# A change to a kernel

A Trainium2 kernel in raw Bass. Each change is traced through the code before it is run; then its result is given, and at the end why.

## The kernel

This version passes the check below. Parts that the changes do not touch are left out, as marked.

~~~python
import concourse.bass as bass
from concourse import mybir
from contextlib import ExitStack
ds = bass.ds
f32 = mybir.dt.float32
bf16 = mybir.dt.bfloat16
i32 = mybir.dt.int32
u32 = mybir.dt.uint32
ALU = mybir.AluOpType
ACT = mybir.ActivationFunctionType
AX = mybir.AxisListType
P = 128
B, C, WID = 8, 128, 32
HW = WID * WID
NT = HW // P
DG, TAPS = 4, 9
CG = C // DG
NOFF = 2 * DG * TAPS
PITCH = WID + 2
PADN = 1280
BASE = 2 * PITCH + 2
CORNER = (0, 1, PITCH, PITCH + 1)
FRONT = 40
TROWS = PADN + FRONT
HEADS = 8
NODES = B * HW
HI = NODES // P
M = NODES
E = 524288
EXP, HF, PAY, RES = 4, 16, 20, 24
NPOS = 66 * 8192
PCOLS = NPOS // P
ROW = 64
ROWBITS = 6
NCH = NPOS // (P * ROW)
NGRP = NODES // 512
NEG = -1e30
E_UNIT, E_CH = 8, 32
E_NU = E_CH // E_UNIT
C_CH, C_GK = 27, 8
C_NCH = -(-E // P // C_CH)
C_GRP = C_NCH // C_GK
C_GC = C_CH * C_GK
C_COLS = C_NCH * C_CH
C_HALVES = C_NCH * E_UNIT // E_CH // 2
class Chain:
    def __init__(self,eng,sem,per=0): self.eng,self.sem,self.per,self.n,self.base=eng,sem,per,0,0
    def body(self,i): self.base=i*self.per; self.n=0
    def end(self): assert self.n==self.per,(self.n,self.per)
    def mark(self,ins): self.n+=1; return ins.then_inc(self.sem,1)
    def sync(self): self.eng.wait_ge(self.sem,self.base+self.n)
    def __call__(self,ins): self.mark(ins); self.sync()
def conv_phase(nc,A,table,x_all,idx_all,w4_all,wdT,ident,dbg=None):
    with ExitStack() as ctx:
        sb=lambda n,s,d: ctx.enter_context(nc.sbuf_tensor(n,s,d))
        pb=lambda n,s,d: ctx.enter_context(nc.psum_tensor(n,s,d))
        sem=lambda n: ctx.enter_context(nc.semaphore("c_"+n))
        w1n=sb("w1n",[P,C*TAPS],f32); w2n=sb("w2n",[NOFF,C*TAPS],f32); wdn=sb("wdn",[P,C*TAPS],f32)
        w1T=sb("w1T",[P,TAPS,P],f32); w2T=sb("w2T",[P,TAPS,NOFF],f32)
        b1=sb("b1c",[P,1],f32); b2=sb("b2c",[P,NOFF],f32)
        gavg=sb("gavg",[P,P],f32)
        bst=sb("bst",[P,B,2,6],f32); mv=sb("mv",[P,B,2],f32)
        mean=sb("mean",[P,B],f32); rstd=sb("rstd",[P,B],f32); dev=sb("dev",[P,B],f32)
        xpad=sb("xpad",[P,2,PADN],f32); hpad=sb("hpad",[P,2,PADN],f32)
        off=sb("off",[NOFF,2,512],f32)
        Fs=sb("Fs",[P,2,10,P],f32)
        pxi=sb("pxi",[P,NT],i32); pyx=sb("pyx",[P,NT,2],f32); yi=sb("yi",[P,NT],i32); xi=sb("xi",[P,NT],i32)
        kyx=sb("kyx",[P,DG*TAPS,2],f32); kyi=sb("kyi",[P,TAPS],i32); kxi=sb("kxi",[P,TAPS],i32)
        gbase=sb("gbase",[P,DG],i32); gbf=sb("gbf",[P,DG],f32)
        basec=sb("basec",[P,NT,NOFF],f32)
        pos=sb("posyx",[P,NT,NOFF],f32); fli=sb("fli",[P,NT,NOFF],i32); fl=sb("fl",[P,NT,NOFF],f32); gt=sb("gt",[P,NT,NOFF],f32)
        whi=sb("whi",[P,NT,NOFF],f32); wlo=sb("wlo",[P,NT,NOFF],f32)
        ixf=sb("ixf",[P,NT,DG*TAPS],f32)
        tp=[pb(f"tp{i}",[P,4,P],f32) for i in range(3)]
        st_ps=pb("st_ps",[P,B],f32)
        c1=[pb(f"c1_{i}",[P,512],f32) for i in range(2)]
        c2=[pb(f"c2_{i}",[P,4,NOFF],f32) for i in range(2)]
        s_const=sem("const"); s_x=sem("x"); s_w=sem("w"); s_b=sem("b"); s_wt=sem("wt"); s_wt_ev=sem("wt_ev")
        s_mean=sem("mean_in"); s_gm=sem("group_mean"); s_var=sem("var_in"); s_gv=sem("group_var"); s_sq=sem("sqrt")
        s_pad=sem("padded"); s_zero=sem("zeroed"); s_c1=sem("conv1_done"); s_h=sem("hidden_ready"); s_c2=sem("conv2_done")
        ztile=sb("ztile",[P,FRONT*DG],f32); s_edge=sem("table_edges")
        s_off=sem("offsets_out"); s_ot=sem("offsets_transposed")
        s_c2r=sem("conv2_read"); s_F=sem("pixels_transposed"); s_Fe=sem("pixels_ready"); s_T=[sem(f"table_written{i}") for i in range(2)]
        s_ch=sem("dve_chain"); s_lp=sem("dve_loop_chain"); s_xfree=sem("xpad_free"); s_base=sem("base_ready"); s_pc=sem("pool_chain")
        T5=table.rearrange("(b rg) (j c) -> b rg j c",b=B,j=4)
        block=ctx.enter_context(nc.Block())
        @block.sync
        def _(sp):
            for b in range(B):
                sp.dma_start(x_all[:,b,:],A['x'][b].rearrange("c h w -> c (h w)")).then_inc(s_x,16)
            sp.dma_start(w1n[:,:],A['L0_conv_w1'].rearrange("o c a b -> o (c a b)")).then_inc(s_w,16)
            sp.dma_start(w2n[:,:],A['L0_conv_w2'].rearrange("o c a b -> o (c a b)")).then_inc(s_w,16)
            sp.dma_start(wdn[:,:],A['L0_conv_wd'].rearrange("o c a b -> o (c a b)")).then_inc(s_w,16)
            sp.dma_start(b1[:,:],A['L0_conv_b1'].rearrange("(p a) -> p a",a=1)).then_inc(s_b,16)
            sp.dma_start(b2[:,:],A['L0_conv_b2'].rearrange("(a n) -> a n",a=1).to_broadcast([P,NOFF])).then_inc(s_b,16)
            sp.wait_ge(s_zero,1)
            for b in range(B):
                for r0 in (0,PADN):
                    sp.dma_start(table[(b*TROWS+r0)*DG:(b*TROWS+r0+FRONT)*DG,:].rearrange("r c -> (r c)").rearrange("(p n) -> p n",p=P),ztile[:,:]).then_inc(s_edge,16)
            sp.wait_ge(s_edge,16*2*B)
            with sp.Fori(0,B//2) as it:
                for q in range(2):
                    b=it*2+q
                    sp.wait_ge(s_Fe,3*b+6)
                    for j in range(4):
                        o=FRONT-CORNER[j]
                        sp.dma_start(T5[ds(b,1),o*DG:(o+PADN)*DG,j,:].rearrange("b (p rg) c -> (b p) rg c",p=P),
                                     Fs[:,q].rearrange("p r (g c) -> p (r g) c",g=DG)).then_inc(s_T[q],16)
            for q in range(2): sp.wait_ge(s_T[q],16*4*B//2)
        @block.gpsimd
        def _(pool):
            pc=Chain(pool,s_pc)
            pc.mark(nc.gpsimd.memset(ident[:,:],0.0)); pc.mark(nc.gpsimd.memset(gavg[:,:],0.25))
            pc(nc.gpsimd.iota(pxi[:,:],pattern=[[P,NT]],base=0,channel_multiplier=1))
            nc.gpsimd.iota(kyi[:,:],pattern=[[1,3],[0,3]],base=-1,channel_multiplier=0)
            nc.gpsimd.iota(kxi[:,:],pattern=[[0,3],[1,3]],base=-1,channel_multiplier=0)
            nc.gpsimd.iota(gbase[:,:],pattern=[[1,DG]],base=DG*(BASE+FRONT),channel_multiplier=0).then_inc(s_const,1)
            nc.gpsimd.affine_select(out=ident[:,:],in_=ident[:,:],compare_op=ALU.not_equal,fill=1.0,base=0,pattern=[[-1,P]],channel_multiplier=1)
            pc(nc.gpsimd.affine_select(out=gavg[:,:],in_=gavg[:,:],compare_op=ALU.is_ge,fill=0.0,base=0,pattern=[[-4,32],[0,4]],channel_multiplier=1))
            nc.gpsimd.affine_select(out=gavg[:,:],in_=gavg[:,:],compare_op=ALU.is_ge,fill=0.0,base=3,pattern=[[4,32],[0,4]],channel_multiplier=-1).then_inc(s_const,1)
        def trs():
            for t in range(TAPS): yield w1n[:,t::TAPS],w1T[:,t,:],P
            for t in range(TAPS): yield w2n[:,t::TAPS],w2T[:,t,:],NOFF
            for t in range(TAPS): yield wdn[:,t::TAPS],wdT[:,t,:],P
        @block.tensor
        def _(pe):
            pe.wait_ge(s_const,2); pe.wait_ge(s_w,48)
            for n,(src,dst,m) in enumerate(trs()):
                if n>=3: pe.wait_ge(s_wt_ev,n-2)
                nc.tensor.transpose(tp[n%3][:,0,0:m],src,ident[0:m,0:m]).then_inc(s_wt,1)
            pe.wait_ge(s_mean,1)
            nc.tensor.matmul(st_ps[:,:],gavg[:,:],mean[:,:],start=True,stop=True).then_inc(s_gm,1)
            pe.wait_ge(s_var,1)
            nc.tensor.matmul(st_ps[:,:],gavg[:,:],dev[:,:],start=True,stop=True).then_inc(s_gv,1)
            pe.wait_ge(s_wt_ev,27)
            pe.sem_inc(s_c1,4); pe.sem_inc(s_F,6); pe.sem_inc(s_c2,4); pe.sem_inc(s_ot,2)
            with pe.Fori(0,B//2) as it:
                for q in range(2):
                    b=it*2+q
                    pe.wait_ge(s_pad,b+1)
                    xv=xpad[:,q]
                    for r in range(3):
                        nt=min(4,10-4*r)
                        pe.wait_ge(s_Fe,3*b+r)
                        for k in range(nt):
                            last=nc.tensor.transpose(tp[r][:,k,:],xv[:,4*r+k::PADN//P],ident[:,:])
                        last.then_inc(s_F,1)
                    for h in range(2):
                        pe.wait_ge(s_off,b*2+h+1)
                        for t in range(TAPS):
                            o=BASE+(16*h+t//3-1)*PITCH+t%3-1
                            last=nc.tensor.matmul(c1[h][:,:],w1T[:,t,:],xv[:,o:o+16*PITCH].rearrange("p (r w) -> p r w",w=PITCH)[:,:,0:WID],start=(t==0),stop=(t==TAPS-1))
                        last.then_inc(s_c1,1)
                    hv=hpad[:,q]
                    pe.wait_ge(s_h,b*2+4)
                    for h in range(2):
                        pe.wait_ge(s_off,b*2+h+1)
                        for t in range(TAPS):
                            o=BASE+(16*h+t//3-1)*PITCH+t%3-1
                            last=nc.tensor.matmul(c1[h][0:NOFF,:],w2T[:,t,:],hv[:,o:o+16*PITCH].rearrange("p (r w) -> p r w",w=PITCH)[:,:,0:WID],start=(t==0),stop=(t==TAPS-1))
                        last.then_inc(s_c2,1)
                    for m in range(NT):
                        if m%4==0:
                            pe.wait_ge(s_off,b*2+m//4+3)
                            pe.wait_ge(s_c2r,b*2+m//4+1)
                        last=nc.tensor.transpose(c2[m//4][:,m%4,:],off[0:NOFF,m//4,(m%4)*P:(m%4+1)*P],ident[0:NOFF,0:NOFF])
                        if m%4==3: last.then_inc(s_ot,1)
        @block.scalar
        def _(act):
            for n,(src,dst,m) in enumerate(trs()):
                act.wait_ge(s_wt,n+1)
                nc.scalar.copy(dst,tp[n%3][:,0,0:m]).then_inc(s_wt_ev,1)
            act.wait_ge(s_var,2)
            nc.scalar.activation(rstd[:,:],rstd[:,:],ACT.Sqrt).then_inc(s_sq,1)
            act.sem_inc(s_Fe,3); act.sem_inc(s_h,2); act.sem_inc(s_off,2)
            act.wait_ge(s_b,32); act.wait_ge(s_zero,1)
            with act.Fori(0,B//2) as it:
                for q in range(2):
                    b=it*2+q
                    act.wait_ge(s_T[q],it*64)
                    for r in range(3):
                        nt=min(4,10-4*r)
                        act.wait_ge(s_F,b*3+r+7)
                        nc.scalar.activation(Fs[:,q,4*r:4*r+nt,:],tp[r][:,0:nt,:],ACT.Identity).then_inc(s_Fe,1)
                    for h in range(2):
                        act.wait_ge(s_c1,b*2+h+5)
                        act.wait_ge(s_c2,b*2+1)
                        o=BASE+16*h*PITCH
                        nc.scalar.activation(hpad[:,q,o:o+16*PITCH].rearrange("p (r w) -> p r w",w=PITCH)[:,:,0:WID],
                            c1[h][:,:].rearrange("p (r w) -> p r w",w=WID),ACT.Identity,bias=b1[:,0:1]).then_inc(s_h,1)
                    for h in range(2):
                        act.wait_ge(s_c2,b*2+h+5)
                        act.wait_ge(s_ot,b*2+h+1)
                        nc.scalar.activation(off[:,h,:],c1[h][0:NOFF,:],ACT.Identity).then_inc(s_off,1)
        @block.vector
        def _(dve):
            ch=Chain(dve,s_ch)
            nc.vector.memset(xpad[:,:,:],0.0)
            ch.mark(nc.vector.memset(ztile[:,:],0.0))
            ch(nc.vector.memset(hpad[:,:,:],0.0))
            dve.sem_inc(s_zero,1)
            ch.mark(nc.vector.memset(idx_all[:,B*NT*36:],0))
            dve.wait_ge(s_const,2)
            nc.vector.tensor_single_scalar(yi[:,:],pxi[:,:],5,op=ALU.logical_shift_right)
            ch(nc.vector.tensor_single_scalar(xi[:,:],pxi[:,:],31,op=ALU.bitwise_and))
            nc.vector.tensor_copy(pyx[:,:,0],yi[:,:])
            nc.vector.tensor_copy(pyx[:,:,1],xi[:,:])
            nc.vector.tensor_copy(gbf[:,:],gbase[:,:])
            kv=kyx[:,:,:].rearrange("p (g k) two -> p g k two",g=DG)
            nc.vector.tensor_copy(kv[:,:,:,0],kyi[:,:].unsqueeze(1).to_broadcast([P,DG,TAPS]))
            ch(nc.vector.tensor_copy(kv[:,:,:,1],kxi[:,:].unsqueeze(1).to_broadcast([P,DG,TAPS])))
            bv=basec[:,:,:].rearrange("p m (k two) -> p m k two",two=2)
            ch(nc.vector.tensor_tensor(bv,pyx[:,:,:].unsqueeze(2).to_broadcast([P,NT,DG*TAPS,2]),kyx[:,:,:].unsqueeze(1).to_broadcast([P,NT,DG*TAPS,2]),ALU.add))
            dve.wait_ge(s_b,32)
            ch(nc.vector.tensor_tensor(basec[:,:,:],basec[:,:,:],b2[:,:].unsqueeze(1).to_broadcast([P,NT,NOFF]),ALU.add))
            dve.wait_ge(s_x,16*B)
            for b in range(B):
                for h in range(2):
                    last=nc.vector.bn_stats(bst[:,b,h,:],x_all[:,b,h*512:(h+1)*512])
            ch(last)
            for b in range(B): last=nc.vector.bn_aggr(mv[:,b,:],bst[:,b,:,:])
            ch(last)
            nc.vector.tensor_copy(mean[:,:],mv[:,:,0]).then_inc(s_mean,1)
            dve.wait_ge(s_gm,1)
            dve.wait_ge(s_mean,1)
            ch(nc.vector.tensor_copy(mean[:,:],st_ps[:,:]))
            ch(nc.vector.tensor_sub(dev[:,:],mv[:,:,0],mean[:,:]))
            ch(nc.vector.tensor_mul(dev[:,:],dev[:,:],dev[:,:]))
            nc.vector.tensor_add(dev[:,:],dev[:,:],mv[:,:,1]).then_inc(s_var,1)
            dve.wait_ge(s_gv,1)
            nc.vector.tensor_scalar_add(rstd[:,:],st_ps[:,:],1e-5).then_inc(s_var,1)
            dve.wait_ge(s_sq,1)
            ch(nc.vector.reciprocal(rstd[:,:],rstd[:,:]))
            dve.sem_inc(s_c2r,2)
            lc=Chain(dve,s_lp,2*LK)
            with dve.Fori(0,B//2) as it:
                lc.body(it)
                for q in range(2):
                    b=it*2+q
                    def normalize(b,q):
                        nc.vector.tensor_scalar(xpad[:,q,BASE:BASE+WID*PITCH].rearrange("p (r w) -> p r w",w=PITCH)[:,:,0:WID],
                            x_all[:,ds(b,1),:].rearrange("p a (r w) -> p (a r) w",w=WID),mean[:,ds(b,1)],rstd[:,ds(b,1)],ALU.subtract,ALU.mult).then_inc(s_pad,1)
# ... lines 243 to 269 left out
LK=32
def compact_phase(nc,A,srclist,seg,res_d,car_d,comp,lim,ident):
    edges=A['L1_ffn_edge_index']
    with ExitStack() as ctx:
        sb=lambda n,s,d: ctx.enter_context(nc.sbuf_tensor(n,s,d))
        pb=lambda n,s,d: ctx.enter_context(nc.psum_tensor(n,s,d))
        sem=lambda n: ctx.enter_context(nc.semaphore("k_"+n))
# ... lines 277 to 281 left out
        V=sb("edge_values",[P,4,C_COLS],bf16)
        incl=sb("k_incl",[P,C_GC],f32); si=sb("k_si",[P,3,C_GC],i32); slot_lo=sb("slot_lo",[P,C_COLS],bf16); slot_hi=sb("slot_hi",[P,C_COLS],bf16)
        vtot=sb("kept",[P,C_NCH],f32); vm=sb("most_kept",[P,1],f32); vmi=sb("most_kept_i",[P,2],i32)
        OS=sb("slot_onehot",[P,2,C_CH,P],bf16); KH=sb("slot_tile",[P,2,C_CH,8],bf16); R=sb("spread",[P,2,C_CH,4,8],bf16)
        pt=pb("k_prefix",[P,2,C_GC],f32); cb=[pb(f"k_slots{i}",[P,4,8],f32) for i in range(2)]
# ... lines 287 to 292 left out
        def _(sp):
            sp.wait_ge(s_z,1)
            for row,t in ((1,dst),(0,src)):
                sp.dma_start(t[:,0:E//P],edges[row].rearrange("(p c) -> p c",p=P)).then_inc(s_ld,16)
            z=zeros[:,:].bitcast(f32)
            sp.dma_start(srclist.rearrange("(p j) one -> p (j one)",p=P),zeros[:,:]).then_inc(s_cl,16)
            sp.dma_start(car_d.rearrange("(p j) k -> p (j k)",p=P),z[:,0:NCH*2*PAY]).then_inc(s_cl,16)
            with sp.Fori(0,5) as k:
                sp.dma_start(seg.rearrange("(p j) c -> p (j c)",p=P)[:,ds(k*PCOLS,PCOLS)],z).then_inc(s_cl,16)
            with sp.Fori(0,RES) as k:
                sp.dma_start(res_d.rearrange("(p j) c -> p (j c)",p=P)[:,ds(k*PCOLS,PCOLS)],z).then_inc(s_cl,16)
            sp.wait_ge(s_cl,16*(7+RES))
        compv=comp[:,:,:,:].rearrange("p v u n -> p v (u n)")
        def n_iters(eng):
            eng.wait_ge(s_lim,1)
            return eng.value_load(lim[0:1,0:1],min_val=C_HALVES,max_val=4*C_HALVES)
        def slot_onehots(eng,it,k,c0,c1):
            return eng.tensor_tensor(OS[:,k%2,c0:c1],slot_lo[:,ds(it*C_GC+k*C_CH+c0,c1-c0)].unsqueeze(2).to_broadcast([P,c1-c0,P]),io_b[:,:].unsqueeze(1).to_broadcast([P,c1-c0,P]),ALU.is_equal)
        @block.gpsimd
        def _(pool):
# ... lines 313 to 316 left out
            iters=n_iters(pool)
            with pool.Fori(0,4) as u, pool.Fori(0,C_GRP) as it, pool.If(u*C_GRP+it<iters):
                for k in range(C_GK):
                    n=(u*C_GRP+it)*C_GK+k; q=k%2
                    pool.wait_ge(s_cm,n+1)
                    pool.wait_ge(s_kh,n+1)
                    nc.gpsimd.tensor_tensor(R[:,q],KH[:,q].unsqueeze(2).to_broadcast([P,C_CH,4,8]),
                        V[:,:,ds(it*C_GC+k*C_CH,C_CH)].rearrange("p v c -> p c v").unsqueeze(3).to_broadcast([P,C_CH,4,8]),ALU.mult).then_inc(s_rp,1)
        @block.tensor
        def _(pe):
            pe.wait_ge(s_b,1)
            pe.sem_inc(s_cm,2)
            with pe.Fori(0,C_GRP) as it:
                pe.wait_ge(s_valid,it+1)
                pe.wait_ge(s_sl,it+1)
                nc.tensor.matmul(pt[:,0,:],before_b[:,:],valid[:,:],start=True,stop=True)
                nc.tensor.matmul(pt[:,1,:],ones_b[:,:],valid[:,:],start=True,stop=True).then_inc(s_pt,1)
            iters=n_iters(pe)
            with pe.Fori(0,4) as u, pe.Fori(0,C_GRP) as it, pe.If(u*C_GRP+it<iters):
                for k in range(C_GK):
                    n=(u*C_GRP+it)*C_GK+k; q=k%2
                    pe.wait_ge(s_oh,n+1)
                    pe.wait_ge(s_rp,n+1)
                    pe.wait_ge(s_cv,n+1)
                    for j in range(C_CH):
                        last=nc.tensor.matmul(cb[q][:,:,:],OS[:,q,j,:],R[:,q,j],start=(j==0),stop=(j==C_CH-1))
                    last.then_inc(s_cm,1)
        @block.scalar
        def _(act):
            act.sem_inc(s_cv,2)
            iters=n_iters(act)
            with act.Fori(0,4) as u, act.Fori(0,C_GRP) as it, act.If(u*C_GRP+it<iters):
                for k in range(C_GK):
                    n=(u*C_GRP+it)*C_GK+k; q=k%2
                    act.wait_ge(s_cm,n+3)
                    nc.scalar.activation(compv[:,:,ds(n*8,8)],cb[q][:,:,:],ACT.Identity).then_inc(s_cv,1)
        @block.vector
        def _(dve):
# ... lines 355 to 357 left out
            ch.mark(nc.vector.memset(ones_b[:,:],1.0)); ch(nc.vector.memset(notfirst[:,:],1.0))
            ch(nc.vector.memset(notfirst[:,::C_CH],0.0))
            dve.wait_ge(s_cst,3)
            ch.mark(nc.vector.tensor_copy(before_b[:,:],before[:,:]))
# ... lines 362 to 365 left out
            gc=Chain(dve,s_g,C_GCH)
            with dve.Fori(0,C_GRP) as it:
                gc.body(it)
                d=dst[:,ds(it*C_GC,C_GC)]; s_=src[:,ds(it*C_GC,C_GC)]
# ... lines 370 to 381 left out
                gc(nc.vector.tensor_tensor_scan(out=incl[:,:],data0=notfirst[:,:],data1=pt[:,1,:],initial=0.0,op0=ALU.mult,op1=ALU.add))
                gc(nc.vector.tensor_copy(vtot[:,ds(it*C_GK,C_GK)],incl[:,C_CH-1::C_CH]))
                gc(nc.vector.tensor_tensor(incl[:,:],incl[:,:],pt[:,1,:],ALU.subtract))
                gc(nc.vector.tensor_tensor(si[:,0],incl[:,:],pt[:,0,:],ALU.add))
# ... lines 386 to 398 left out
            iters=n_iters(dve)
            with dve.Fori(0,4) as u, dve.Fori(0,C_GRP) as it, dve.If(u*C_GRP+it<iters):
                for k in range(C_GK):
                    n=(u*C_GRP+it)*C_GK+k; q=k%2
                    dve.wait_ge(s_cm,n+1)
                    nc.vector.tensor_tensor(KH[:,q],slot_hi[:,ds(it*C_GC+k*C_CH,C_CH)].unsqueeze(2).to_broadcast([P,C_CH,8]),io_b[:,ds(u*8,8)].unsqueeze(1).to_broadcast([P,C_CH,8]),ALU.is_equal).then_inc(s_kh,1)
                    slot_onehots(nc.vector,it,k,0,C_CH).then_inc(s_oh,1)
def rank_phase(nc,srclist,comp,lim,start_f,end_f,ident):
    ctx=ExitStack()
    with ctx:
        sb=lambda n,s,d: ctx.enter_context(nc.sbuf_tensor(n,s,d))
        pb=lambda n,s,d: ctx.enter_context(nc.psum_tensor(n,s,d))
        sem=lambda n: ctx.enter_context(nc.semaphore("r_"+n))
        iota_i=sb("iota_i",[P,P],i32); iota_b=sb("iota_b",[P,P],bf16); iota1_b=sb("iota1_b",[P,P],bf16)
        ident_b=sb("ident_b",[P,P],bf16); node=sb("node",[P,HI],i32); sti=sb("r_sti",[P,HI],u32)
        before=sb("before",[P,P],f32)
        dropped=sb("dropped",[P,E_CH],f32)
        OL=sb("OL",[P,2,E_UNIT,P],bf16); OH=sb("OH",[P,2,E_UNIT,HI],bf16)
        OLT=sb("OLT",[P,2,2,4,P],f32)
# ... lines 418 to 422 left out
        D=[pb(f"D{i}",[P,E_UNIT,HI],f32) for i in range(2)]
        OLT16=sb("OLT16",[P,2,2,4,P],bf16); notbefore=sb("notbefore",[P,P],bf16)
        T=[pb(f"T{i}",[P,4,P],bf16) for i in range(2)]
        G=[pb(f"G{i}",[P,4,P],f32) for i in range(2)]
        PP=[pb(f"PP{i}",[P,E_UNIT,HI],f32) for i in range(2)]
        S={n: sem(n) for n in (
# ... lines 429 to 432 left out
        def s(n): return S[n]
        compv=comp[:,:,:,:].rearrange("p v u n -> p v (u n)")
        def n_iters(eng): return eng.value_load(lim[0:1,0:1],min_val=C_HALVES,max_val=4*C_HALVES)
        def part_of(v,it,half,u=0,n=E_CH): return compv[:,v,ds((it*2+half)*E_CH+u*E_UNIT,n)]
# ... lines 437 to 448 left out
            def put(pos_ap,val_ap,done):
                nc.gpsimd.indirect_dma_start(out=srclist,out_offset=bass.IndirectOffsetOnAxis(ap=pos_ap,axis=0),in_=val_ap,in_offset=None,
                    bounds_check=NPOS-1,oob_is_err=False).then_inc(done,16)
# ... lines 452 to 533 left out
        def _(dve):
            ch=s("dve_chain"); k=[0]
            def link(ins):
                k[0]+=1; ins.then_inc(ch,1); dve.wait_ge(ch,k[0])
# ... lines 538 to 544 left out
            def onehots(it,half,u):
                q=u%2
                nc.vector.tensor_tensor(OL[:,q],part_of(0,it,half,u,E_UNIT).unsqueeze(2).to_broadcast([P,E_UNIT,P]),
                    iota1_b[:,:].unsqueeze(1).to_broadcast([P,E_UNIT,P]),ALU.is_equal)
                return nc.vector.tensor_tensor(OH[:,q],part_of(1,it,half,u,E_UNIT).unsqueeze(2).to_broadcast([P,E_UNIT,HI]),
                    iota_b[:,0:HI].unsqueeze(1).to_broadcast([P,E_UNIT,HI]),ALU.is_equal)
# ... lines 551 to 572 left out
            with dve.Fori(0,4*C_HALVES) as it, dve.If(it<iters):
                for half in range(2):
                    c=[0]
                    K=E_NU+1
                    def sl(ins):
                        c[0]+=1; ins.then_inc(s("m_chain"),1); dve.wait_ge(s("m_chain"),it*2*K+half*K+c[0])
                    def gen(u):
                        n=it*2*E_NU+half*E_NU+u
                        dve.wait_ge(s("p_done"),n+1)
                        onehots(it,half,u).then_inc(s("oh_ready"),1)
                    def snapshot(u):
                        n=it*2*E_NU+half*E_NU+u
                        dve.wait_ge(s("d_done"),n+1)
                        dve.wait_ge(s("p_done"),n+1)
                        dve.wait_ge(s("snap_ready"),n+1)
                        nc.vector.tensor_copy(snap[:,u%2,0],snap[:,1-u%2,E_UNIT])
                        nc.vector.tensor_tensor(snap[:,u%2,1:E_UNIT+1],D[u%2][:,:,:],snap[:,1-u%2,E_UNIT:E_UNIT+1,:].to_broadcast([P,E_UNIT,HI]),ALU.add).then_inc(s("snap_ready"),1)
                    def extract(u):
                        n=it*2*E_NU+half*E_NU+u
                        dve.wait_ge(s("p_done"),n+3)
                        dve.wait_ge(s("p_free"),n+2)
                        sl(nc.vector.tensor_tensor(prod[:,:,:],PP[u%2][:,:,:],OH[:,u%2],ALU.mult))
                        nc.vector.tensor_reduce(posf[:,E_UNIT*u:E_UNIT*(u+1)],prod[:,:,:],axis=AX.X,op=ALU.add).then_inc(s("p_free"),1)
# ... lines 596 to 609 left out
def mix_phase(nc,A,table,x_all,t_all,idx_all,w4_all,wdT,ident):
    with ExitStack() as ctx:
        sb=lambda n,s,d: ctx.enter_context(nc.sbuf_tensor(n,s,d))
        sem=lambda n: ctx.enter_context(nc.semaphore("m_"+n))
        bank=[ctx.enter_context(nc.psum_tensor(f"bank{i}",[P,4,P],f32)) for i in range(8)]
# ... lines 615 to 622 left out
        KT=sb("KT",[P,8,P],f32); V=sb("V",[P,8,P],f32); QT=sb("QT",[P,HW],f32)
# ... lines 624 to 640 left out
        def _(sp):
            for n,(src,_) in enumerate(parts):
                if n>=2: sp.wait_ge(s_wt,n-1)
                sp.dma_start(wbuf(n),src).then_inc(s_w[n%2],16)
        @block.gpsimd
        def _(pool):
            with pool.Fori(0,B*NT) as g:
                for k in range(3):
                    pool.wait_ge(s_stage[k],g+1)
                    pool.sem_inc(s_go,1)
                    for i in range(12):
                        nc.gpsimd.indirect_dma_start(out=patch[:,k,i//DG,i%DG,:],out_offset=None,in_=table,
                            in_offset=bass.IndirectOffsetOnAxis(ap=stage[:,k,i:i+1],axis=0)).then_inc(s_patch[k],16)
# ... lines 654 to 661 left out
            def sample(g,k):
                pe.wait_ge(s_wp,g*3+k+1)
                pe.wait_ge(s_ve,g*3+k)
                for t in range(3): last=nc.tensor.transpose(bank[6][:,t,:],wsum[:,k,t,:],ident[:,:])
                last.then_inc(s_v,1)
            def project(g,k):
                pe.wait_ge(s_ve,g*3+k+1)
                if k==0: pe.wait_ge(s_rl,g)
                for t in range(3):
                    last=nc.tensor.matmul(bank[7][:,0,:],vT[:,k,t,:],wdT[:,3*k+t,:],start=(k+t==0),stop=(k==2 and t==2))
                last.then_inc(s_pj,1)
                if k==2:
                    pe.wait_ge(s_xs,g+1)
                    pe.wait_ge(s_t,g)
                    nc.tensor.transpose(bank[7][:,1,:],xs[:,:],ident[:,:]).then_inc(s_conv,1)
            def queries(hh):
                pe.wait_ge(s_wqh,hh+1)
                pe.wait_ge(s_p,hh*NT+7)
                for i in range(2):
                    nc.tensor.matmul(bank[i][:,:,:],wqh[:,:],tnT[:,i*512:(i+1)*512],start=True,stop=True).then_inc(s_q,1)
            def scores(hh,i):
                if i==0: pe.wait_ge(s_qe,hh*2+2)
                elif i==1: pe.wait_ge(s_gs,hh*2)
                else: pe.wait_ge(s_p,hh*NT+i+7)
                for k in range(2):
                    last=nc.tensor.matmul(bank[2*(i%2)+k][:,:,:],QT[:,i*P:(i+1)*P],KT[:,4*k:4*k+4,:],start=True,stop=True)
                last.then_inc(s_s,1)
            def gather(hh,i):
                pe.wait_ge(s_p,hh*NT+i+9); pe.wait_ge(s_wo,hh*NT+i+1)
                for k in range(2):
                    last=nc.tensor.matmul(bank[4+k][:,:,:],wos[:,i%2,:],pr[:,i%2,k*512:(k+1)*512],start=(i==0),stop=(i==NT-1))
                last.then_inc(s_g,1)
# ... lines 694 to 737 left out
            def samples_out(g,k):
                act.wait_ge(s_v,g*3+k+4)
                act.wait_ge(s_pj,g*3+k+1)
                nc.scalar.activation(vT[:,k],bank[6][:,0:3,:],ACT.Identity).then_inc(s_ve,1)
            def relu(g):
                act.wait_ge(s_conv,g+1)
                act.wait_ge(s_t,g)
                nc.scalar.activation(rl[:,:],bank[7][:,0,:],ACT.Relu).then_inc(s_rl,1)
            def queries_out(hh):
                for i in range(2):
                    act.wait_ge(s_q,hh*2+i+1)
                    nc.scalar.activation(QT[:,i*512:(i+1)*512],flat(bank[i][:,:,:]),ACT.Identity).then_inc(s_qe,1)
# ... lines 750 to 797 left out
            def x_tile(b,m,g):
                dve.wait_ge(s_conv,g)
                nc.vector.tensor_copy(xs[:,:],x_all[:,ds(b,1),ds(m*P,P)].rearrange("p a n -> p (a n)")).then_inc(s_xs,1)
# ... lines 801 to 814 left out
            def add_conv(g):
                dve.wait_ge(s_rl,g+1)
                nc.vector.tensor_tensor(t_all[:,ds(g,1),:].rearrange("p a c -> p (a c)"),bank[7][:,1,:],rl[:,:],ALU.add).then_inc(s_t,1)
            def maximum(hh,i):
                q=i%2; hc.base=hh*HKM
                if i==0: hc.n=0
                dve.wait_ge(s_s,hh*NT+i+1)
                hc.mark(nc.vector.reduce_max(mx2[:,q,0:1],flat(bank[2*q][:,:,:]),AX.X))
                hc(nc.vector.reduce_max(mx2[:,q,1:2],flat(bank[2*q+1][:,:,:]),AX.X))
                hc(nc.vector.tensor_tensor(mx[:,q:q+1],mx2[:,q,0:1],mx2[:,q,1:2],ALU.max))
                nc.vector.tensor_scalar_mul(nmx[:,q:q+1],mx[:,q:q+1],-0.25).then_inc(s_m,1)
            def scale_wo(hh,i):
                q=i%2
                dve.wait_ge(s_p,hh*NT+i+9)
                hc(nc.vector.tensor_tensor(sm[:,q:q+1],sm2[:,q,0:1],sm2[:,q,1:2],ALU.add))
                hc(nc.vector.reciprocal(ri[:,q:q+1],sm[:,q:q+1]))
                nc.vector.tensor_scalar(wos[:,q,:],WoT[:,i,:],ri[:,q:q+1],None,ALU.mult).then_inc(s_wo,1)
# ... lines 832 to 869 left out
LKM=17; HKM=8*5
def gat_phase(nc,A,O,t_all,start_f,end_f,srclist,seg,pay_d,res_d,car_d,y_d,ident):
    with ExitStack() as ctx:
        sb=lambda n,s,d: ctx.enter_context(nc.sbuf_tensor(n,s,d))
        sem=lambda n: ctx.enter_context(nc.semaphore("g_"+n))
        bank=[ctx.enter_context(nc.psum_tensor(f"gb{i}",[P,4,P],f32)) for i in range(8)]
        W=sb("Wg",[P,HF],f32); att=sb("att",[P,2,HF],f32); cst=sb("lncst",[P,3,HF],f32)
# ... lines 877 to 894 left out
        def n_end(eng):
            eng.wait_ge(s_eni,1)
            return eng.value_load(eni[P-1:P,HI-1:HI],min_val=NODES-1,max_val=NPOS-1)
        def group(c):
            return nc.s_assert_within(c,0,NGRP-1,skip_runtime_bounds_check_because="it stands where the chunk is known to be under NGRP")
        def on(c,end): return c*(P*ROW)<=end
        with ExitStack() as loop:
            lb=lambda n,s,d: loop.enter_context(nc.sbuf_tensor(n,s,d))
# ... lines 903 to 1057 left out
                    def take_h(m):
                        g=b*NT+m
                        dve.wait_ge(s_h,g+3)
                        nc.vector.tensor_copy(h_all[:,ds(g,1),:].rearrange("p a k -> p (a k)"),bank[2+m%2][:,0,0:HF]).then_inc(s_he,1)
# ... lines 1062 to 1157 left out
        with ExitStack() as tail:
            lb=lambda n,s,d: tail.enter_context(nc.sbuf_tensor(n,s,d))
# ... lines 1160 to 1163 left out
            s_ch=tail.enter_context(nc.semaphore("g_tail_chain"))
            block=tail.enter_context(nc.Block())
            @block.sync
            def _(sp):
                with sp.Fori(0,NGRP//2) as it:
                    for q in range(2):
                        sp.wait_ge(s_yu,it*2+q+1)
                        sp.sem_inc(s_go,1)
                        sp.dma_start(ysb[:,q].rearrange("p m n -> p (m n)"),yv[ds(it*2+q,1),:,:].rearrange("a p n -> (a p) n")).then_inc(s_yl[q],16)
            @block.tensor
            def _(pe):
                with pe.Fori(0,NGRP//2) as it:
                    for q in range(2):
                        c=it*2+q
                        pe.wait_ge(s_acc,c+1)
                        pe.wait_ge(s_oe,c+1)
                        for m in range(4): last=nc.tensor.transpose(bank[q][:,m,:],acc4[:,q,m,:],ident[:,:])
                        last.then_inc(s_o,1)
# ... lines 1182 to 1273 left out
C_GCH=20
SCK=57
LKM=17; HKM=40
def program(nc, A, O):
    with ExitStack() as ctx:
        keep = lambda n, s, d: ctx.enter_context(nc.sbuf_tensor(n, s, d))
        dram = lambda n, s, d: nc.dram_tensor(n, s, d, kind="Internal").ap()
# ... lines 1281 to 1290 left out
        with ExitStack() as edges:
            comp = edges.enter_context(nc.sbuf_tensor("kept_edges", [P, 4, 4, C_NCH * E_UNIT], bf16))
            lim = edges.enter_context(nc.sbuf_tensor("iterations", [P, 1], i32))
# ... lines 1294 to 1296 left out
        with ExitStack() as images:
            hold = lambda n, s, d: images.enter_context(nc.sbuf_tensor(n, s, d))
# ... lines 1299 to 1305 left out
def kernel(**inputs):
    import numpy as np
    import concourse.bacc as bacc
    from concourse.bass_utils import run_bass_kernel_spmd
    nc = bacc.Bacc("TRN2", target_bir_lowering=False, num_devices=1)
    arrays = {name: np.ascontiguousarray(a) for name, a in inputs.items()}
    A = {name: nc.dram_tensor(name, a.shape, mybir.dt.from_np(a.dtype), kind="ExternalInput").ap()
         for name, a in arrays.items()}
    O = {"out": nc.dram_tensor("out", (B, C, WID, WID), f32, kind="ExternalOutput").ap()}
    program(nc, A, O)
    result = run_bass_kernel_spmd(nc, [arrays], core_ids=[0])
    return result.results[0]["out"]
~~~

## The check

Each version is built for the chip and then run in the instruction-level simulator with its race detector on. The run must end, and the outputs must be finite and agree with the reference within bounds. A version can fail by a data race, a semaphore race, a deadlock, NaN or inf, wrong values, a read of memory that it has not written, or a refusal by the build. The simulator fills memory that was never written with NaN and refuses most reads of bytes that still belong to an earlier tile.

## Change 1, to the kernel above

~~~diff
--- before.py
+++ after.py
@@ -37,9 +37,9 @@
 NEG = -1e30
 E_UNIT, E_CH = 8, 32
 E_NU = E_CH // E_UNIT
-C_CH, C_GK = 27, 8
-C_NCH = -(-E // P // C_CH)
-C_GRP = C_NCH // C_GK
+C_CH, C_GK = 29, 8
+C_GRP = -(-E // P // (C_CH * C_GK))
+C_NCH = C_GRP * C_GK
 C_GC = C_CH * C_GK
 C_COLS = C_NCH * C_CH
 C_HALVES = C_NCH * E_UNIT // E_CH // 2
~~~

### Trace

1. The diff has one hunk. `C_CH` goes 27→29. `C_GRP` becomes the ceiling of columns over `C_CH*C_GK`, and `C_NCH` becomes `C_GRP*C_GK`. These reach `V`, `incl`, `si`, `slot_lo`, `slot_hi`, `vtot`, `OS`, `KH`, `R`, `pt`, `comp`, the loop bounds, and `C_HALVES` in both phases.

2. Numbers before: E//P=4096, C_NCH=152, C_GRP=19, C_GC=216, C_COLS=4104, C_HALVES=152*8//32//2=19. After: -524288//128=-4096, and -4096//232=-18, so C_GRP=18. Then C_NCH=144, C_GC=232, C_COLS=4176 and C_HALVES=1152//32//2=18. All 4096 columns are covered, since 17*232=3944 would fall short and 4176 does not. The definition order is legal, as `C_GRP` uses only `E`, `P`, `C_CH` and `C_GK`.

3. Does `pt` still fit a bank? `[P,2,C_GC]` f32 is 2*232*4=1856 bytes, under 2048. Each matmul has 232 moving columns, under 512. The two `start=True` groups share the bank, but each is a single matmul on its own columns. The Trainium skill's PSUM page says the first-matmul flag clears bits and leaves data, so `pt[:,0]` survives. Fits.

4. Can a chunk overflow its slots? A chunk holds at most 29*128=3712 edges. Pass u selects 8 high values via `io_b[:,ds(u*8,8)]`, times 128 low values from `slot_lo`, giving 1024 slots; four passes give 4096. 3712 is below 4096, so even a fully kept chunk fits (a `C_CH` of 33 would not). For kept edges high values reach at most 29 and low at most 128, so bf16 holds both exactly. Prefix sums to 3712 are exact in f32.

5. Do the phases agree on the iteration space? The compact loop tests `u*C_GRP+it<iters`, with `iters` bounded by C_HALVES and 4*C_HALVES. C_GRP=18 and C_HALVES=18, equal as 19 and 19 were. One group writes 8 chunks*8=64 columns of `compv`; one rank iteration reads two halves of 32, which is 64. First trip: n=0..7 writes columns 0..63, and rank it=0 reads 0..63. Middle: u=1, it=0 gives n=144, column 1152, and rank it=18 reads from 18*64=1152. Last: u=3, it=17, k=7 gives n=575, columns 4600..4607; rank it=71, half 1 ends at 4608. `comp` has 4*144*8=4608 columns. Exact.

6. Is the semaphore arithmetic intact? Each group has C_GK=8 chunks, even, so q=k%2 equals n%2. `s_cm` starts at 2; DVE waits n+1 before reusing `KH` and `OS`, and Pool waits the same before `R`. PE waits `s_cv` at n+1 with 2 seeded, and ACT waits `s_cm` at n+3. For n=2 in slot 0, the wait of 3 means matmul chunk 0 is done. At n=575 the same spacing holds. `gc` counts C_GCH=20 per group; the printed links are per group and not per column. The left-out compact lines cannot be counted, but no printed link depends on `C_CH`.

7. Are the reset and count strides right? `notfirst[:,::C_CH]` hits 0,29,...,203, eight entries in 232. `incl[:,C_CH-1::C_CH]` hits 28,...,231, also eight, matching `vtot[:,ds(it*C_GK,C_GK)]`. The last write is 136..143 of 144. These strides close.

8. The tail grows from 8 to 80 columns. DMA fills `t[:,0:E//P]`, and columns 4096..4175 need a fill. Chunk 141 spans 4089..4117, while 142 and 143 are wholly padding. Whoever fills the tail is in left-out compact lines; the earlier version also had a non-empty tail, but whether that fill is written by symbol cannot be read. A wholly empty chunk gives zero one-hot matches and zeros in `comp`, like any unused slot.

9. Space: `V` +576 bytes, `OS` +1024, `R` +256, `KH` +64, `si` +192, `incl` +64, `slot_lo`/`slot_hi` +288, edge arrays about +576 if sized by C_COLS; `comp` falls 38912→36864. Net growth is about 1 KiB. The full total cannot be formed, though the large visible items come to about 160 KiB against about 208 KiB usable.

10. Are the new shapes legal? `R` and `KH` broadcasts stay within SBUF for Pool and DVE, and the matmul accumulates 29 steps with start at j=0 and stop at j=28. The larger chunk may raise the pass count in `lim`; its formula is left out, and the guards allow up to four passes.

11. Weighing: no printed line breaks. The riskiest new access is the read of the wider tail at 4096..4175, whose fill is unseen; next is slot capacity, closed by 3712<4096 over `Fori(0,4)` as u. The forecast is that the version passes.

Verdict before the run: it passes the check (chance of passing: 86 in 100).

### Result

The version passed the check.

## Why change 1 passed

A near version read memory that it had not written, or went out of bounds:

~~~text
RuntimeError: Attempt to read data for sbuf tensor kept (id: 28) accessed memory that's partially uninitialized
~~~

From that version to this one:

~~~diff
--- before.py
+++ after.py
@@ -39,6 +39,6 @@
 E_NU = E_CH // E_UNIT
 C_CH, C_GK = 29, 8
-C_NCH = -(-E // P // C_CH)
-C_GRP = C_NCH // C_GK
+C_GRP = -(-E // P // (C_CH * C_GK))
+C_NCH = C_GRP * C_GK
 C_GC = C_CH * C_GK
 C_COLS = C_NCH * C_CH
~~~

`C_GRP=-(-E // P // (C_CH * C_GK))` and `C_NCH=C_GRP*C_GK` hold the result: 4096 columns over 232 round up to 18 groups, so there are 144 chunks. The group loop `dve.Fori(0,C_GRP)` writes `vtot[:,ds(it*C_GK,C_GK)]` at 0..7 up to 136..143, which is all of `vtot=sb("kept",[P,C_NCH],f32)`.

The near version rounded chunks up and groups down. It had 142 chunks, and 142//8 is 17 groups, so the last write was 128..135. Columns 136..141 of `kept` had no writer, and the message names exactly that tensor as partially uninitialized. The reading instruction is not printed; likely it is the maximum that feeds `vm=sb("most_kept",[P,1],f32)`. The same 17 groups cover only 3944 of 4096 edge columns, so 152 columns per partition would have been left out (not run past the stop).

The starting kernel used those floor lines safely because with 27 the chunk count is 152, exactly 19*8.

The rule comes from the code: for an array that is read in full and that only the group loop writes, the extent allocated must equal the extent the group loop writes. The message confirms it. `C_HALVES` is 18 as well, so the rank loop meets the same 4608 columns of `comp`.

On a chip. No chip run of this version is shown, and a pass in the simulator leaves that open.

The trace in hindsight. The forecast was right. Steps 2 and 7 decided it: 18 groups reach column 4176, and the last `vtot` write is 136..143 of 144. Step 5 rightly matched the compact and rank loops at 18 each. Step 8 rested on left-out lines for the fill of columns 4096..4175, and the pass settles that no unwritten tail was read in the run. Step 9 used array sizes that are partly unprinted; the accepted build settles the space. Step 6 left the unseen links of `gc` open, and the completed run settles that their count still fits `C_GCH=20`. Step 10 left the pass count open; the run stayed within its guards for these inputs.

To carry over. When a chunk width changes and chunks are processed in fixed groups, check that the chunk count is an exact multiple of the group size, and that the last group's write reaches the end of every array sized by the chunk count.
